# A change to a kernel

A Trainium2 kernel in Tile for eight cores. Each change is traced through the code before it is run; then its result is given, and at the end why.

## The inputs

From the reference program:

~~~python
kernel_name = 'mk_prb_d2_jaxref_r8_bd7df1'
~~~

The reference program's inputs, by name, type and shape, before any split over the cores:

~~~text
L0_attn_x: bfloat16 [8, 256, 128]
L0_attn_Wq: bfloat16 [128, 128]
L0_attn_bq: bfloat16 [128]
L0_attn_Wk: bfloat16 [128, 128]
L0_attn_bk: bfloat16 [128]
L0_attn_Wv: bfloat16 [128, 128]
L0_attn_bv: bfloat16 [128]
L0_attn_Wo: bfloat16 [128, 128]
L0_attn_bo: bfloat16 [128]
L0_ffn_Wr: bfloat16 [128, 8]
L0_ffn_W1: bfloat16 [8, 128, 512]
L0_ffn_b1: bfloat16 [8, 512]
L0_ffn_W2: bfloat16 [8, 512, 128]
L0_ffn_b2: bfloat16 [8, 128]
L1_attn_Wq: bfloat16 [128, 128]
L1_attn_bq: bfloat16 [128]
L1_attn_Wk: bfloat16 [128, 32]
L1_attn_bk: bfloat16 [32]
L1_attn_Wv: bfloat16 [128, 32]
L1_attn_bv: bfloat16 [32]
L1_attn_Wo: bfloat16 [128, 128]
L1_attn_bo: bfloat16 [128]
L1_ffn_ln_scale: bfloat16 [128]
L1_ffn_ln_bias: bfloat16 [128]
L1_ffn_router_w: bfloat16 [8, 128]
L1_ffn_router_b: bfloat16 [8]
L1_ffn_up_w: bfloat16 [8, 512, 128]
L1_ffn_up_b: bfloat16 [8, 512]
L1_ffn_down_w: bfloat16 [8, 128, 512]
L1_ffn_down_b: bfloat16 [8, 128]
~~~

## The kernel

This version passes the check below.

~~~python
import ml_dtypes
import numpy as np
from concourse import mybir
P = 128
F32 = mybir.dt.float32
BF = mybir.dt.bfloat16
ACT = mybir.ActivationFunctionType
ALU = mybir.AluOpType
AX = mybir.AxisListType
ET = mybir.EngineType
SHARD = ("core_a", "core_b", "hbm")
CAP = 40
SCALE = float(1.0 / np.sqrt(8.0))
def input_shard_spec():
    return {
        "L0_attn_x": (SHARD, None, None),
        "L1_ffn_up_w": (SHARD, None, None),
        "L1_ffn_down_w": (SHARD, None, None),
        "L1_ffn_up_b": (SHARD, None),
    }
def _const_a():
    k = np.arange(P)[:, None]
    q = np.arange(P)[None, :]
    ident = (k == q).astype(np.float32)
    tri = (k < q).astype(np.float32) - 512.0 * ident
    iota = np.broadcast_to(np.arange(CAP)[None, :], (P, CAP)).astype(np.float32)
    hm = np.stack([((np.arange(P) // 8) % 4 == i).astype(np.float32) for i in range(4)], axis=1)
    return np.concatenate([ident, tri, iota, hm], axis=1).astype(ml_dtypes.bfloat16)
def _const_blk(n, m):
    return np.kron(np.eye(n), np.ones((1, m))).astype(ml_dtypes.bfloat16)
def _const_8():
    k = np.arange(8)[:, None]
    pairm = (np.arange(512)[None, :] // P == k // 2)
    par = (np.arange(P)[None, :] // 64 == k % 2)
    hmt = ((np.arange(P)[None, :] // 8) % 4 == k)
    blk4 = (np.arange(512)[None, :] // P == k)
    return np.concatenate([_const_blk(8, CAP), pairm, par, hmt, blk4], axis=1).astype(ml_dtypes.bfloat16)
def _const_masks():
    p = np.arange(P)[:, None]
    n = np.arange(4 * P)[None, :] // P
    return np.concatenate([(p // 8) % 4 == n, p // 32 == n, p <= np.arange(P)[None, :]], axis=1).astype(ml_dtypes.bfloat16)
def _const_f32():
    inv = 1.0 / 10000.0 ** (np.arange(0, 8, 2, dtype=np.float32) / 8)
    ang = np.arange(256, dtype=np.float32)[None, :] * inv[:, None]
    cos, sin = np.cos(ang), np.sin(ang)
    ta = np.concatenate([cos, -cos], axis=0)
    tb = np.concatenate([-sin, sin], axis=0)
    return np.concatenate([np.tile(ta, (16, 1)), np.tile(tb, (16, 1))], axis=1).astype(np.float32)
def kernel(tc, ins, outs):
    nc = tc.nc
    out = outs[0]
    from contextlib import ExitStack
    with ExitStack() as ctx:
        w = ctx.enter_context(tc.sbuf_pool(name="w", bufs=1))
        sb = ctx.enter_context(tc.sbuf_pool(name="sb", bufs=2))
        ps2 = ctx.enter_context(tc.psum_pool(name="ps2", bufs=1))
        ps1 = ctx.enter_context(tc.psum_pool(name="ps1", bufs=1))
        sh = ctx.enter_context(tc.sbuf_pool(name="sh", bufs=4))
        w3 = ctx.enter_context(tc.sbuf_pool(name="w3", bufs=1))
        psa = ctx.enter_context(tc.psum_pool(name="psa", bufs=1))
        def T(shape, dt, name):
            return w.tile(shape, dt, name=name)
        bturn = [0]
        def big():
            bturn[0] ^= 1
            return ps2.tile([P, 1024], F32, name="big", tag="b%d" % bturn[0])
        turn = [0]
        def one(dt=F32, slot=None):
            if slot is None:
                slot = turn[0]
                turn[0] = (slot + 1) % 3
            return (psa if slot == 3 else ps1).tile([P, 512 if dt == F32 else 1024], dt, name="one_f" if dt == F32 else "one_b",
                                                    tag="acc" if slot == 3 else "c%d" % slot)
        mm = nc.tensor.matmul
        V, A, G = nc.vector, nc.scalar, nc.gpsimd
        ctx.enter_context(tc.manual_schedule(engines={ET.PE, ET.DVE, ET.Activation, ET.Pool, ET.SP}))
        def load(key, shape, view, eng):
            t = T(shape, BF, key)
            eng.dma_start(out=t[:], in_=view)
            return t
        def row(key, n, eng):
            return load(key, [1, n], ins[key][:].rearrange("(o n) -> o n", o=1), eng)
        def mat(key, n, eng):
            return load(key, [P, n], ins[key][:, :], eng)
        S = nc.sync
        x_sb = load("x_sb", [P, 2, P], ins["L0_attn_x"][0].rearrange("(i p) c -> p i c", p=P), S)
        ca = T([P, 2 * P + CAP + 4], BF, "ca")
        A.dma_start(out=ca[:], in_=nc.inline_tensor(_const_a(), name="cad")[:])
        ident, tri, iota = ca[:, 0:P], ca[:, P:2 * P], ca[:, 2 * P:2 * P + CAP]
        wq0 = mat("L0_attn_Wq", P, S)
        wr0 = mat("L0_ffn_Wr", 8, A)
        c8 = T([8, 8 * CAP + 512 + P + P + 512], BF, "c8")
        G.dma_start(out=c8[:], in_=nc.inline_tensor(_const_8(), name="cbd")[:])
        blk8, pairm, par = c8[:, 0:8 * CAP], c8[:, 8 * CAP:8 * CAP + 512], c8[:, 8 * CAP + 512:8 * CAP + 640]
        hmt, blk4 = c8[0:4, 8 * CAP + 640:8 * CAP + 768], c8[0:4, 8 * CAP + 768:]
        bq0 = load("L0_attn_bq", [4, P], ins["L0_attn_bq"][:].rearrange("(o n) -> o n", o=1).to_broadcast([4, P]), G)
        wk0 = mat("L0_attn_Wk", P, G)
        b1 = load("L0_ffn_b1", [8, 512], ins["L0_ffn_b1"][:, :], S)
        w1 = load("L0_ffn_W1", [P, 8, 512], ins["L0_ffn_W1"][:].rearrange("e c h -> c e h"), S)
        wv0 = mat("L0_attn_Wv", P, S)
        bv0 = load("L0_attn_bv", [P, P], ins["L0_attn_bv"][:].rearrange("(o n) -> o n", o=1).to_broadcast([P, P]), S)
        b2 = load("L0_ffn_b2", [8, P], ins["L0_ffn_b2"][:, :], S)
        w2 = load("L0_ffn_W2", [P, 8, 4, P], ins["L0_ffn_W2"][:].rearrange("e (p j) c -> p e j c", j=4), S)
        wcat = T([P, 200], BF, "wcat")
        brow = T([1, 192], BF, "brow")
        LW = (("q", 0, P), ("k", P, 32), ("v", 160, 32))
        for nm, c0, n in LW:
            S.dma_start(out=wcat[:, c0:c0 + n], in_=ins["L1_attn_W" + nm][:, :])
        bo0 = load("L0_attn_bo", [P, P], ins["L0_attn_bo"][:].rearrange("(o n) -> o n", o=1).to_broadcast([P, P]), S)
        upn = load("L1_ffn_up_w", [P, 4, P], ins["L1_ffn_up_w"][0].rearrange("(j p) h -> p j h", p=P), S)
        wo0 = mat("L0_attn_Wo", P, S)
        dnn = load("L1_ffn_down_w", [P, 512], ins["L1_ffn_down_w"][0], S)
        for nm, c0, n in LW:
            S.dma_start(out=brow[:, c0:c0 + n], in_=ins["L1_attn_b" + nm][:].rearrange("(o n) -> o n", o=1))
        rb = row("L1_ffn_router_b", 8, S)
        upb = load("L1_ffn_up_b", [P, 4], ins["L1_ffn_up_b"][0].rearrange("(j p) -> p j", p=P), S)
        cf = T([P, 2, 256], F32, "cf")
        S.dma_start(out=cf[:].rearrange("p a t -> p (a t)"), in_=nc.inline_tensor(_const_f32(), name="cfd")[:])
        wo1 = mat("L1_attn_Wo", P, S)
        bo1 = load("L1_attn_bo", [P, P], ins["L1_attn_bo"][:].rearrange("(o n) -> o n", o=1).to_broadcast([P, P]), S)
        msk = T([P, 9, P], BF, "msk")
        S.dma_start(out=msk[:].rearrange("p a q -> p (a q)"), in_=nc.inline_tensor(_const_masks(), name="cmd")[:])
        hmx, gmx, cm = msk[:, 0:4], msk[:, 4:8], msk[:, 8]
        dnb = load("L1_ffn_down_b", [8, P], ins["L1_ffn_down_b"][:, :], S)
        wu = T([P, 512], BF, "wu")
        V.memset(wu[:], 0.0)
        wqm = T([P, 4, P], BF, "wqm")
        V.memset(wqm[:], 0.0)
        mean = T([P, P], BF, "mean")
        V.memset(mean[:], 1.0 / P)
        ones = T([1, 256], BF, "ones")
        V.memset(ones[:], 1.0)
        half = T([P, 4], F32, "half")
        V.memset(half[:], -0.5)
        onesf = T([P, P], BF, "onesf")
        V.memset(onesf[:], 1.0)
        hT = T([P, 32 * CAP + 64], BF, "hT")
        V.memset(hT[:, 32 * CAP:], 0.0)
        va0 = T([P, 2, 16, 9], BF, "va0")
        V.memset(va0[:], 1.0)
        va1 = T([P, 2, 4, 9], BF, "va1")
        V.memset(va1[:], 1.0)
        dg = T([P, 2, 8, 64], BF, "dg")
        kms = [T([P, 4, 256], BF, "km%d" % i) for i in range(2)]
        V.memset(kms[0][:], 0.0)
        warm = one(slot=3)
        def fill(n, cols=512, t=None):
            t = warm if t is None else t
            for _ in range(n):
                mm(t[:, 0:cols], lhsT=wu[:, 0:P], rhs=wu[:, 0:cols], start=True, stop=True)
        fill(5)
        def stats(src, mv, i):
            st = sb.tile([P, 6], F32, name="bnst")
            V.bn_stats(out=st[:], in_=src)
            V.bn_aggr(out=mv[:, i, :], in_=st[:])
        def rsqrt(dst, src):
            n = src.shape[-1]
            t = sb.tile([P, n], F32, name="rsq%d" % n)
            V.tensor_scalar(out=t[:], in0=src, scalar1=1e-5, scalar2=None, op0=ALU.add)
            G.tensor_tensor(out=dst, in0=t[:], in1=half[:, 0:n], op=ALU.pow)
        rcs = T([P, 2, 2, 16], F32, "rcs")
        class Attn:
            def __init__(s, nm, kT, qx, va, nrep):
                s.nm, s.kT, s.qx, s.va, s.nrep = nm, kT, qx, va, nrep
                s.kt = lambda r, kt: s.kT[r, kt * P:(kt + 1) * P]
                s.km = kms[int(nm[1])]
                s.pT = T([P, 3, 4, 4, P], BF, nm + "pT")
                s.c = T([P, 2, P], BF, nm + "ctx")
                s.cT = T([P, 256], BF, nm + "ctxT")
                s.rc = rcs[:, int(nm[1])]
                s.blocks = [(0, 0), (1, 1), (0, 1)]
                s.cp = {}
            def scores(s, b, half, sel=True):
                kt, qt = s.blocks[b]
                p = big()
                for gg in range(2):
                    g = 2 * half + gg
                    r = slice(32 * g, 32 * g + 32)
                    if b == 0 or (b, half, s.nm) == (2, 1, "a0"):
                        mm(p[:, gg * 512:(gg + 1) * 512], lhsT=s.kt(r, kt), rhs=s.qx[r, qt], start=True, stop=True)
                    else:
                        mm(p[:, gg * 512:(gg + 1) * 512], lhsT=s.km[:, g, kt * P:(kt + 1) * P], rhs=s.qx[:, qt], start=True, stop=True)
                s.exp(b, half, p, sel)
            def exp(s, b, half, p, sel=True):
                kt, qt = s.blocks[b]
                pv = s.pT[:, b, 2 * half:2 * half + 2, :, :].rearrange("p g i q -> p (g i q)")
                A.activation(out=pv, in_=p[:], func=ACT.Exp, scale=SCALE)
                if sel:
                    s.select(b, half)
            def select(s, b, half):
                kt, qt = s.blocks[b]
                if kt == qt:
                    p4 = s.pT[:, b, 2 * half:2 * half + 2, :, :].rearrange("p g i q -> p (g i) q")
                    G.affine_select(out=p4, in_=p4, pattern=[[0, 8], [1, P]], base=0, channel_multiplier=-1,
                                    compare_op=ALU.is_ge, fill=0.0)
            def select_v(s, b, half):
                p4 = s.pT[:, b, 2 * half:2 * half + 2, :, :].rearrange("p g i q -> p (g i) q")
                V.tensor_tensor(out=p4, in0=p4, in1=cm.unsqueeze(1).to_broadcast([P, 8, P]), op=ALU.mult)
            def pv(s, b, half, slot=None):
                kt, qt = s.blocks[b]
                bl = [x for x, (k_, q_) in enumerate(s.blocks) if q_ == qt]
                if b == bl[0] and half == 0:
                    s.cp[qt] = one(slot=slot)
                cp = s.cp[qt]
                for h in range(8 * half, 8 * half + 8):
                    mm(cp[:, h * 9:(h + 1) * 9], lhsT=s.pT[:, b, h // 4, h % 4, :], rhs=s.va[:, kt, h // s.nrep, :],
                       start=(b == bl[0] and h == 0), stop=(b == bl[-1]), skip_group_check=True)
            def exact(s, maskq, negs):
                neg = w3.tile([P, 2, 16], F32, name=s.nm + "neg")
                for g in range(4):
                    r = slice(32 * g, 32 * g + 32)
                    for qt in range(2):
                        nk = (qt + 1) * P
                        p = big()
                        for i in range(4):
                            for kt in range(qt + 1):
                                c0 = i * nk + kt * P
                                mm(p[:, c0:c0 + P], lhsT=s.qx[r, qt, i, :], rhs=s.kt(r, kt), start=(c0 % 512 == 0), stop=(kt < qt),
                                   skip_group_check=True)
                        for i in range(4):
                            c0 = i * nk + qt * P
                            mm(p[:, c0:c0 + P], lhsT=ident, rhs=maskq, start=False, stop=True, skip_group_check=True)
                        V.tensor_reduce(out=neg[:, qt, 4 * g:4 * g + 4], in_=p[:, 0:4 * nk].rearrange("p (i k) -> p i k", i=4),
                                        axis=AX.X, op=ALU.max, negate=True)
                V.tensor_copy(out=negs[:, 0], in_=neg[:])
                V.tensor_tensor(out=negs[:, 1], in0=neg[:], in1=negs[:, 0], op=ALU.subtract)
                for b, (kt, qt) in enumerate(s.blocks):
                    for half in range(2):
                        p = big()
                        for gg in range(2):
                            g = 2 * half + gg
                            r = slice(32 * g, 32 * g + 32)
                            mm(p[:, gg * 512:(gg + 1) * 512], lhsT=s.kt(r, kt), rhs=s.qx[r, qt], start=True, stop=False,
                               skip_group_check=True)
                            for i in range(4):
                                for t in range(2):
                                    mm(p[:, gg * 512 + i * P:gg * 512 + (i + 1) * P],
                                       lhsT=negs[:, t, qt, 4 * g + i:4 * g + i + 1].to_broadcast([P, P]), rhs=ident,
                                       start=False, stop=(t == 1), skip_group_check=True)
                        s.exp(b, half, p)
                for b in range(3):
                    for half in range(2):
                        s.pv(b, half)
                    if b != 1:
                        s.norm(s.blocks[b][1])
                for qt in range(2):
                    s.transp(qt)
            def norm(s, qt):
                c3 = s.cp[qt][:, 0:144].rearrange("p (h d) -> p h d", d=9)
                V.reciprocal(out=s.rc[:, qt, :], in_=c3[:, :, 8])
                V.tensor_tensor(out=s.c[:, qt, :].rearrange("p (h d) -> p h d", d=8), in0=c3[:, :, 0:8],
                                in1=s.rc[:, qt, :].unsqueeze(2).to_broadcast([P, 16, 8]), op=ALU.mult)
            def transp(s, qt, slot=None, copy=None):
                p = one(BF, slot)
                nc.tensor.transpose(p[:, 0:P], s.c[:, qt, :], ident)
                (copy or V.tensor_copy)(out=s.cT[:, qt * P:(qt + 1) * P], in_=p[:, 0:P])
        def top2_bufs(nm):
            return T([P, 2, 8], F32, nm + "mx"), T([P, 2, 8], BF, nm + "m"), T([P, 2, 8], F32, nm + "e")
        upf = T([P, 4, P], BF, "upf")
        mv0 = T([P, 2, 2], F32, "mv0")
        r0 = T([P, 2], F32, "r0")
        st0 = T([P, 2, 6], F32, "st0")
        ve0 = T([P, 2], F32, "ve0")
        for i in range(2):
            V.bn_stats(out=st0[:, i, :], in_=x_sb[:, i, :])
        for i in range(2):
            V.bn_aggr(out=mv0[:, i, :], in_=st0[:, i, :])
        for i in range(2):
            V.tensor_scalar(out=ve0[:, i:i + 1], in0=mv0[:, i, 1:2], scalar1=1e-5, scalar2=None, op0=ALU.add)
            G.tensor_tensor(out=r0[:, i:i + 1], in0=ve0[:, i:i + 1], in1=half[:, 0:1], op=ALU.pow)
        G.memset(dg[:], 0.0)
        rw = load("L1_ffn_router_w", [8, P], ins["L1_ffn_router_w"][:, :], G)
        lns = load("L1_ffn_ln_scale", [P, 1], ins["L1_ffn_ln_scale"][:].rearrange("(p o) -> p o", o=1), G)
        lnb = load("L1_ffn_ln_bias", [P, 1], ins["L1_ffn_ln_bias"][:].rearrange("(p o) -> p o", o=1), G)
        rebase = T([P, P], BF, "rebase")
        xn1 = T([P, 2, P], BF, "xn1")
        a = wqm[:]
        V.tensor_copy(out=type(a)(tensor=a.tensor, offset=a.offset, ap=[a.ap[0], [P + 8, 4], [32, 4], [1, 8]]),
                      in_=wq0[:].rearrange("c (g h d) -> c h g d", g=4, h=4))
        bqm = T([4, P], BF, "bqm")
        V.tensor_tensor(out=bqm[:], in0=bq0[:], in1=hmt, op=ALU.mult)
        px = one(BF, 0)
        for i in range(2):
            nc.tensor.transpose(px[:, i * P:(i + 1) * P], x_sb[:, i, :], ident)
        xT = T([P, 256], BF, "xT")
        A.copy(out=xT[:], in_=px[:, 0:256])
        fill(1)
        pc = one(slot=1)
        mm(pc[:, 0:8], lhsT=mean[:], rhs=wr0[:], start=True, stop=True)
        qks = [big(), big()]
        mm(qks[0][:, 0:512], lhsT=bqm[:], rhs=blk4, start=True, stop=False, skip_group_check=True)
        fill(1, 256)
        xn = T([P, 2, P], BF, "xn0")
        xnT = T([P, 256], BF, "xnT")
        kT0 = T([P, 256], BF, "kT0")
        qx0 = T([P, 2, 4, P], BF, "qx0")
        a0 = Attn("a0", kT0, qx0, va0, 1)
        wrc = T([P, 8], F32, "wrc")
        V.tensor_tensor(out=wrc[:], in0=wr0[:], in1=pc[:, 0:8], op=ALU.subtract)
        V.tensor_scalar(out=xn[:, 0, :], in0=x_sb[:, 0, :], scalar1=mv0[:, 0, 0:1], scalar2=r0[:, 0:1],
                        op0=ALU.subtract, op1=ALU.mult)
        wrh = T([P, 2, 8], BF, "wrh")
        V.tensor_copy(out=wrh[:, 0, :], in_=wrc[:])
        V.tensor_scalar(out=xn[:, 1, :], in0=x_sb[:, 1, :], scalar1=mv0[:, 1, 0:1], scalar2=r0[:, 1:2],
                        op0=ALU.subtract, op1=ALU.mult)
        pn = [one(BF, 2), one(BF, 1)]
        for i in range(2):
            ti = slice(i * P, (i + 1) * P)
            nc.tensor.transpose(pn[i][:, 0:P], xn[:, i, :], ident)
            V.tensor_copy(out=xnT[:, ti].bitcast(F32), in_=pn[i][:, 0:P].bitcast(F32))
            if i == 0:
                V.tensor_tensor(out=wrh[:, 1, :], in0=wrc[:], in1=wrh[:, 0, :], op=ALU.subtract)
                fill(1, 256)
        lp = one(slot=0)
        for i in range(2):
            ti = slice(i * P, (i + 1) * P)
            qk = qks[i]
            mm(qk[:, 512:512 + P], lhsT=wk0[:], rhs=xnT[:, ti], start=True, stop=True)
            for h in range(4):
                mm(qk[:, h * P:(h + 1) * P], lhsT=wqm[:, h, :], rhs=xnT[:, ti], start=False, stop=True, skip_group_check=True)
            if i == 0:
                mm(qks[1][:, 0:512], lhsT=bqm[:], rhs=blk4, start=True, stop=False, skip_group_check=True)
                for ii in range(2):
                    for t in range(2):
                        mm(lp[:, ii * 8:(ii + 1) * 8], lhsT=xT[:, ii * P:(ii + 1) * P], rhs=wrh[:, t, :],
                           start=(ii == 0 and t == 0), stop=(t == 1), skip_group_check=True)
        lp3 = lp[:, 0:16].rearrange("p (i e) -> p i e", i=2)
        V.tensor_copy(out=kT0[:, 0:P], in_=qks[0][:, 512:512 + P])
        A.copy(out=qx0[:, 0].rearrange("p h t -> p (h t)"), in_=qks[0][:, 0:512])
        fill(2)
        mx0, m0, e0 = top2_bufs("t0")
        for i in range(2):
            V.max(out=mx0[:, i, :], in_=lp3[:, i, :])
        V.tensor_tensor(out=m0[:], in0=lp3, in1=mx0[:, :, 1:2].to_broadcast([P, 2, 8]), op=ALU.is_ge)
        V.tensor_copy(out=kT0[:, P:256], in_=qks[1][:, 512:512 + P])
        pp = one(slot=2)
        mm(pp[:, 0:8], lhsT=tri, rhs=m0[:, 0, :], start=True, stop=True, skip_group_check=True)
        mm(pp[:, 8:16], lhsT=onesf[:], rhs=m0[:, 0, :], start=False, stop=False, skip_group_check=True)
        mm(pp[:, 8:16], lhsT=tri, rhs=m0[:, 1, :], start=False, stop=True, skip_group_check=True)
        for g in range(4):
            r = slice(32 * g, 32 * g + 32)
            G.tensor_copy(out=a0.km[r, g], in_=kT0[r])
        A.copy(out=qx0[:, 1].rearrange("p h t -> p (h t)"), in_=qks[1][:, 0:512])
        a0.scores(0, 0)
        dl0 = T([P, 2, 8], F32, "dl0")
        V.tensor_tensor(out=dl0[:], in0=lp3, in1=mx0[:, :, 0:1].to_broadcast([P, 2, 8]), op=ALU.subtract)
        dd = T([P, 16, CAP], BF, "dd")
        V.scalar_tensor_tensor(out=dd[:], in0=pp[:, 0:16].unsqueeze(2).to_broadcast([P, 16, CAP]), scalar=512.0,
                               in1=iota.unsqueeze(1).to_broadcast([P, 16, CAP]), op0=ALU.add, op1=ALU.is_equal)
        V.tensor_tensor(out=dl0[:], in0=dl0[:], in1=r0[:].unsqueeze(2).to_broadcast([P, 2, 8]), op=ALU.mult)
        A.activation(out=e0[:], in_=dl0[:], func=ACT.Exp)
        a0.scores(0, 1)
        vp = one(slot=3)
        for i in range(2):
            mm(vp[:, i * P:(i + 1) * P], lhsT=xnT[:, i * P:(i + 1) * P], rhs=wv0[:], start=(i == 0), stop=True, skip_group_check=True)
        bp = one(slot=1)
        for i in range(2):
            mm(bp[:, 0:8 * CAP], lhsT=xn[:, i, :], rhs=dd[:, 8 * i:8 * i + 8].rearrange("p e c -> p (e c)"),
               start=(i == 0), stop=(i == 1))
        bufT = T([P, 8, CAP], BF, "bufT")
        V.tensor_copy(out=bufT[:].rearrange("p e c -> p (e c)"), in_=bp[:, 0:8 * CAP])
        sm0 = T([P, 2], F32, "sm0")
        V.tensor_reduce(out=sm0[:], in_=e0[:], axis=AX.X, op=ALU.add)
        V.reciprocal(out=sm0[:], in_=sm0[:])
        g0 = T([P, 2, 8], BF, "g0")
        V.tensor_tensor(out=g0[:], in0=e0[:], in1=sm0[:].unsqueeze(2).to_broadcast([P, 2, 8]), op=ALU.mult)
        def hcol(e, j):
            e0_ = (e // 3) * 3
            ne = min(3, 8 - e0_)
            return (e0_ * 4 + j * ne + (e - e0_)) * CAP
        def up0_bias(eg, slot):
            ne, e0_ = len(eg), eg[0]
            hp = one(slot=slot)
            for j in range(4):
                mm(hp[:, j * ne * CAP:(j + 1) * ne * CAP], lhsT=b1[:, j::4], rhs=blk8[:, e0_ * CAP:(e0_ + ne) * CAP],
                   start=(j == 0), stop=False, skip_group_check=True)
            return hp
        def up0(eg, hp):
            base = hcol(eg[0], 0)
            for e in eg:
                for j in range(4):
                    c0 = hcol(e, j) - base
                    mm(hp[:, c0:c0 + CAP], lhsT=w1[:, e, j::4], rhs=bufT[:, e, :], start=False, stop=True, skip_group_check=True)
        def relu0(eg, hp):
            base, n = hcol(eg[0], 0), len(eg) * 4 * CAP
            V.tensor_scalar(out=hT[:, base:base + n], in0=hp[:, 0:n], scalar1=0.0, scalar2=None, op0=ALU.max)
        def y0_mm(pr):
            for j in range(4):
                for o in range(2):
                    c0 = hcol(2 * pr + o, j)
                    mm(yp[64 * o:64 * o + 64, pr * P:(pr + 1) * P], lhsT=hT[:, c0:c0 + 64], rhs=w2[:, 2 * pr + o, j, :],
                       start=False, stop=(j == 3), skip_group_check=True)
        GR = (range(0, 3), range(3, 6), range(6, 8))
        hp0 = up0_bias(GR[0], 2)
        b2x = T([8, 4, P], BF, "b2x")
        V.tensor_tensor(out=b2x[:], in0=b2[:].unsqueeze(1).to_broadcast([8, 4, P]), in1=pairm.rearrange("k (r c) -> k r c", r=4),
                        op=ALU.mult)
        a0.scores(1, 0)
        up0(GR[0], hp0)
        relu0(GR[0], hp0)
        V.tensor_tensor(out=dg[:, :, :, 0:CAP], in0=dd[:].rearrange("p (i e) c -> p i e c", i=2),
                        in1=g0[:].unsqueeze(3).to_broadcast([P, 2, 8, CAP]), op=ALU.mult)
        a0.scores(1, 1)
        hp1 = up0_bias(GR[1], 0)
        up0(GR[1], hp1)
        relu0(GR[1], hp1)
        V.tensor_tensor(out=va0[:, :, :, 0:8], in0=vp[:, 0:256].rearrange("p (i h d) -> p i h d", i=2, d=8),
                        in1=bv0[:].rearrange("p (h d) -> p h d", d=8).unsqueeze(1).to_broadcast([P, 2, 16, 8]), op=ALU.add)
        a0.scores(2, 0)
        hp2 = up0_bias(GR[2], 1)
        yp = one(slot=2)
        mm(yp[:], lhsT=par, rhs=b2x[:].rearrange("k r c -> k (r c)"), start=True, stop=False, skip_group_check=True)
        up0(GR[2], hp2)
        relu0(GR[2], hp2)
        a0.scores(2, 1)
        y0_mm(0)
        G.tensor_copy(out=rebase[:], in_=ident)
        G.tensor_scalar(out=rebase[0:1, :], in0=ident[0:1, :], scalar1=-1.0, scalar2=None, op0=ALU.add)
        G.memset(xn1[:, :, 0:1], 1.0)
        xf = T([P, 2, P], F32, "xf")
        x0 = T([P, 2, 2, P], BF, "x0")
        G.tensor_tensor(out=xf[:], in0=x_sb[:], in1=bo0[:].unsqueeze(1).to_broadcast([P, 2, P]), op=ALU.add)
        G.tensor_copy(out=x0[:, 0], in_=xf[:])
        G.tensor_tensor(out=x0[:, 1], in0=xf[:], in1=x0[:, 0], op=ALU.subtract)
        a0.pv(0, 0, 1)
        a0.pv(0, 1)
        rp = one(BF, 3)
        nc.tensor.transpose(rp[:, 0:8], rw[:], ident[0:8, 0:8])
        rwT = T([P, 8], BF, "rwT")
        V.tensor_copy(out=rwT[:], in_=rp[:, 0:8])
        lnsf = T([P, 1], F32, "lnsf")
        V.tensor_copy(out=lnsf[:], in_=lns[:])
        V.tensor_scalar(out=wcat[:, 192:200], in0=rp[:, 0:8], scalar1=lnsf[:], scalar2=None, op0=ALU.mult)
        tp = one(BF, 0)
        for i in range(2):
            for pr in range(4):
                k = i * 4 + pr
                nc.tensor.transpose(tp[:, k * P:(k + 1) * P], dg[:, i, 2 * pr:2 * pr + 2, :].rearrange("p e c -> p (e c)"), ident)
        dgT = T([P, 2, 4, P], BF, "dgT")
        A.copy(out=dgT[:].rearrange("p i k t -> p (i k t)").bitcast(F32), in_=tp[:].bitcast(F32))
        nup = T([P, 4], F32, "nup")
        V.tensor_scalar(out=nup[:], in0=upn[:, :, 0], scalar1=-1.0, scalar2=None, op0=ALU.mult)
        for pr in range(1, 3):
            y0_mm(pr)
        a0.norm(0)
        y0_mm(3)
        y0 = T([P, 4, P], BF, "y0")
        A.copy(out=y0[:].rearrange("p k c -> p (k c)"), in_=yp[:])
        for j in range(4):
            A.activation(out=upf[:, j, :], in_=upn[:, j, :], func=ACT.Identity, bias=nup[:, j:j + 1])
        A.copy(out=upf[:, :, 0:1], in_=upb[:].unsqueeze(2))
        wt = big()
        mm(wt[:, 0:200], lhsT=rebase[:], rhs=wcat[:], start=True, stop=False, skip_group_check=True)
        mm(wt[:, 0:192], lhsT=ident[0:1, :], rhs=brow[:], start=False, stop=True, skip_group_check=True)
        a0.transp(0, 3)
        acc_b = big()
        accs = [one(slot=1)[:, 0:P], acc_b[:, 0:P]]
        def acc0(i):
            for t in range(2):
                mm(accs[i], lhsT=ident, rhs=x0[:, t, i, :], start=(t == 0), stop=False)
        acc0(0)
        x1 = T([P, 2, P], F32, "x1")
        mv1 = T([P, 2, 2], F32, "mv1")
        r1 = T([P, 2], F32, "r1")
        st1 = T([P, 2, 6], F32, "st1")
        ve1 = T([P, 2], F32, "ve1")
        def acc_y(i):
            for pr in range(4):
                mm(accs[i], lhsT=dgT[:, i, pr, :], rhs=y0[:, pr, :], start=False, stop=False)
        def acc_w(i):
            mm(accs[i], lhsT=a0.cT[:, i * P:(i + 1) * P], rhs=wo0[:], start=False, stop=True)
        def ln1(i):
            V.bn_aggr(out=mv1[:, i, :], in_=st1[:, i, :])
            V.tensor_scalar(out=ve1[:, i:i + 1], in0=mv1[:, i, 1:2], scalar1=1e-5, scalar2=None, op0=ALU.add)
            G.tensor_tensor(out=r1[:, i:i + 1], in0=ve1[:, i:i + 1], in1=half[:, 0:1], op=ALU.pow)
        wab = T([P, 2, 2, P], BF, "wab")
        wvr = T([P, 40], BF, "wvr")
        def wab_copy(s_, ab):
            a = wt[:, s_ * P:(s_ + 1) * P]
            two = [1, 2] if ab == 0 else [-1, 2]
            dims = [[8, 16], two, [2, 4]] if s_ == 0 else [[8, 4], [0, 4], two, [2, 4]]
            src = type(a)(tensor=a.tensor, offset=a.offset + ab, ap=[a.ap[0]] + dims)
            d = wab[:, ab, s_, :]
            d = d.rearrange("c (h t f) -> c h t f", t=2, f=4) if s_ == 0 else d.rearrange("c (g i t f) -> c g i t f", g=4, i=4, t=2)
            V.tensor_copy(out=d, in_=src)
        x1T = T([P, 256], BF, "x1T")
        qk1 = T([P, 2, 2, P], BF, "qk1")
        qx1 = T([P, 2, 4, P], BF, "qx1")
        a1 = Attn("a1", None, qx1, va1, 4)
        a1.kt = lambda r, kt: qk1[r, kt, 1, :]
        AB = ((0, 0), (0, 1), (1, 0), (1, 1))
        v2 = T([P, 2], F32, "v2")
        r2 = T([P, 2], F32, "r2")
        def router1_r2():
            G.tensor_tensor(out=v2[:], in0=r1[:], in1=r1[:], op=ALU.mult)
            G.tensor_tensor(out=v2[:], in0=v2[:], in1=mv1[:, :, 1], op=ALU.mult)
            G.tensor_scalar(out=v2[:], in0=v2[:], scalar1=1e-5, scalar2=None, op0=ALU.add)
            G.tensor_tensor(out=r2[:], in0=v2[:], in1=half[:, 0:2], op=ALU.pow)
        def xn_1(i):
            V.tensor_scalar(out=xn1[:, i, 1:P], in0=accs[i][:, 1:P], scalar1=mv1[:, i, 0:1], scalar2=r1[:, i:i + 1],
                            op0=ALU.subtract, op1=ALU.mult)
        def tr_1(i, slot):
            p = one(BF, slot)
            nc.tensor.transpose(p[:, 0:P], xn1[:, i, :], ident)
            A.copy(out=x1T[:, i * P:(i + 1) * P].bitcast(F32), in_=p[:, 0:P].bitcast(F32))
        def rot_mm(i, dst):
            for n, (ab, s_) in enumerate(AB):
                mm(dst[:, n * P:(n + 1) * P], lhsT=wab[:, ab, s_, :], rhs=x1T[:, i * P:(i + 1) * P], start=(n == 0), stop=True,
                   skip_group_check=True)
        def rotate(i, src, mid=None):
            t_ = sb.tile([P, 2, 2, P], F32, name="rot")
            s4 = src.rearrange("p (a s t) -> p a s t", a=2, s=2)
            if i == 0:
                V.tensor_tensor(out=t_[:], in0=s4, in1=cf[:, :, i * P:(i + 1) * P].unsqueeze(2).to_broadcast([P, 2, 2, P]), op=ALU.mult)
            else:
                for s_ in range(2):
                    V.tensor_tensor(out=t_[:, :, s_], in0=s4[:, :, s_], in1=cf[:, :, i * P:(i + 1) * P], op=ALU.mult)
            if mid is not None:
                mid()
            if i == 0:
                V.tensor_tensor(out=qk1[:, i, 0], in0=t_[:, 0, 0], in1=t_[:, 1, 0], op=ALU.add)
                G.tensor_tensor(out=qk1[:, i, 1], in0=t_[:, 0, 1], in1=t_[:, 1, 1], op=ALU.add)
            else:
                for s_ in range(2):
                    V.tensor_tensor(out=qk1[:, i, s_], in0=t_[:, 0, s_], in1=t_[:, 1, s_], op=ALU.add)
            V.tensor_tensor(out=qx1[:, i], in0=qk1[:, i, 0, :].unsqueeze(1).to_broadcast([P, 4, P]), in1=hmx, op=ALU.mult)
        def group_keys1(i):
            V.tensor_tensor(out=a1.km[:, :, i * P:(i + 1) * P], in0=qk1[:, i, 1, :].unsqueeze(1).to_broadcast([P, 4, P]), in1=gmx,
                            op=ALU.mult)
        x1p = T([P, 2, P], F32, "x1p")
        def perm(dst, src, ts=(0, 1)):
            for t in ts:
                for i in range(2):
                    S.dma_start(out=dst[64 * t:64 * t + 64, i], in_=src[i::2, t])
        def layer1_v(slot=None):
            vp1 = one(slot=slot)
            for i in range(2):
                mm(vp1[:, i * 32:(i + 1) * 32], lhsT=x1T[:, i * P:(i + 1) * P], rhs=wvr[:, 0:32], start=(i == 0), stop=True,
                   skip_group_check=True)
            V.tensor_copy(out=va1[:, :, :, 0:8], in_=vp1[:, 0:64].rearrange("p (i h d) -> p i h d", i=2, d=8))
        def router1_mm(slot=None):
            lp1 = one(slot=slot)
            for i in range(2):
                mm(lp1[:, i * 8:(i + 1) * 8], lhsT=x1T[:, i * P:(i + 1) * P], rhs=wvr[:, 32:40], start=(i == 0), stop=True, skip_group_check=True)
            return lp1
        acc_y(0)
        acc_w(0)
        wab_copy(0, 0)
        wab_copy(0, 1)
        V.bn_stats(out=st1[:, 0, :], in_=accs[0])
        wab_copy(1, 0)
        ln1(0)
        wab_copy(1, 1)
        a0.pv(1, 0, 0)
        a0.pv(1, 1)
        a0.pv(2, 0)
        a0.pv(2, 1)
        mine = T([P, 1024], BF, "mine")
        every = T([P, 8, 1024], BF, "every")
        sends = ExitStack()
        cc = sends.enter_context(tc.collective(replica_groups=[list(range(8))], shared_outs=[every[:]], sems=1))
        a0.norm(1)
        V.tensor_copy(out=wvr[:], in_=wt[:, 160:200])
        xn_1(0)
        acc0(1)
        acc_y(1)
        fw1 = one(slot=2)
        fill(1, 512, fw1)
        a0.transp(1, 3, A.copy)
        kc = T([P, 8], F32, "kc")
        mm(fw1[:, 0:8], lhsT=lnb[:].to_broadcast([P, P]), rhs=rwT[:], start=True, stop=False, skip_group_check=True)
        mm(fw1[:, 0:8], lhsT=ones[:, 0:P], rhs=rb[:], start=False, stop=True, skip_group_check=True)
        V.tensor_copy(out=kc[:], in_=fw1[:, 0:8])
        tr_1(0, 0)
        A.copy(out=x1[:, 0, :], in_=accs[0])
        perm(x1p[:], x1[:], (0,))
        acc_w(1)
        V.bn_stats(out=st1[:, 1, :], in_=accs[1])
        ln1(1)
        rph = [one(slot=0), None]
        rot_mm(0, rph[0])
        pt = one(BF, 2)
        for j in range(4):
            nc.tensor.transpose(pt[:, j * P:(j + 1) * P], upf[:, j, :], ident)
            nc.tensor.transpose(pt[:, 512 + j * P:512 + (j + 1) * P], dnn[:, j * P:(j + 1) * P], ident)
        A.copy(out=mine[:].bitcast(F32), in_=pt[:].bitcast(F32))
        fillt = big()
        fill(3, 512, fillt)
        def mid():
            xn_1(1)
        rph[1] = one(slot=1)
        rotate(0, rph[0], mid)
        inc = cc.remote_dma_broadcast_einops(every[:], mine[:], remote_sem=cc.sems[0], repeat="R p f -> S p R f")
        cc.wait_inc(cc.sems[0], inc, acquire=[every[:]])
        sends.close()
        group_keys1(0)
        tr_1(1, 3)
        A.copy(out=x1[:, 1, :], in_=accs[1])
        perm(x1p[:], x1[:], (1,))
        rot_mm(1, rph[1])
        router1_r2()
        a1.scores(0, 0)
        a1.scores(0, 1, False)
        fillt2 = one(slot=2)
        fill(4, 512, fillt2)
        rotate(1, rph[1])
        group_keys1(1)
        layer1_v(3)
        lp1 = router1_mm(0)
        lg1 = T([P, 2, 8], F32, "lg1")
        dl1 = T([P, 2, 8], F32, "dl1")
        sm1 = T([P, 2], F32, "sm1")
        g1 = T([P, 2, 8], F32, "g1")
        g1p = T([P, 2, 8], F32, "g1p")
        g1b = T([P, 2, 8], BF, "g1b")
        mx1, m1, e1 = top2_bufs("t1")
        def router1(lp1):
            for i in range(2):
                V.scalar_tensor_tensor(out=lg1[:, i, :], in0=lp1[:, i * 8:(i + 1) * 8], scalar=r2[:, i:i + 1], in1=kc[:],
                                       op0=ALU.mult, op1=ALU.add)
            for i in range(2):
                V.max(out=mx1[:, i, :], in_=lg1[:, i, :])
            V.tensor_tensor(out=dl1[:], in0=lg1[:], in1=mx1[:, :, 0:1].to_broadcast([P, 2, 8]), op=ALU.subtract)
            V.tensor_tensor(out=m1[:], in0=lg1[:], in1=mx1[:, :, 1:2].to_broadcast([P, 2, 8]), op=ALU.is_ge)
            A.activation(out=e1[:], in_=dl1[:], func=ACT.Exp)
        def gates1():
            V.tensor_tensor(out=e1[:], in0=e1[:], in1=m1[:], op=ALU.mult)
            V.tensor_reduce(out=sm1[:], in_=e1[:], axis=AX.X, op=ALU.add)
            V.reciprocal(out=sm1[:], in_=sm1[:])
            V.tensor_tensor(out=g1[:], in0=e1[:], in1=sm1[:].unsqueeze(2).to_broadcast([P, 2, 8]), op=ALU.mult)
            perm(g1p[:], g1[:])
            V.tensor_copy(out=g1b[:], in_=g1[:])
        gT = T([8, 256], BF, "gT")
        def finish1_g(slot=None):
            gp = one(BF, slot)
            for i in range(2):
                nc.tensor.transpose(gp[0:8, i * P:(i + 1) * P], g1b[:, i, :], ident)
            V.tensor_copy(out=gT[:], in_=gp[0:8, 0:256])
        def finish1_a(slot=None):
            acc1 = one(slot=slot)
            for i in range(2):
                mm(acc1[:, i * P:(i + 1) * P], lhsT=gT[:, i::2], rhs=dnb[:], start=(i == 0), stop=False, skip_group_check=True)
            return acc1
        def finish1_b(acc1):
            for i in range(2):
                mm(acc1[:, i * P:(i + 1) * P], lhsT=a1.cT[:, i::2], rhs=wo1[:], start=False, stop=True, skip_group_check=True)
            V.tensor_tensor(out=x2[:].rearrange("p i c -> p (i c)"), in0=acc1[:, 0:256], in1=x1p[:].rearrange("p i c -> p (i c)"), op=ALU.add)
        def add_bo1():
            G.tensor_tensor(out=x1p[:], in0=x1p[:], in1=bo1[:].unsqueeze(1).to_broadcast([P, 2, P]), op=ALU.add)
        x2 = T([P, 2, P], F32, "x2")
        xo = T([P, 2, P], BF, "xo")
        a1.scores(2, 0)
        router1(lp1)
        a1.select_v(0, 1)
        a1.scores(1, 0)
        gates1()
        a1.pv(0, 0, 1)
        a1.scores(1, 1, False)
        a1.pv(0, 1)
        a1.norm(0)
        a1.scores(2, 1)
        a1.select_v(1, 1)
        finish1_g(0)
        flag = T([1, 1], mybir.dt.int32, "flag")
        def check():
            ok = T([P, 2, 2, 16], F32, "ok")
            okb = T([P, 1], BF, "okb")
            V.tensor_scalar(out=ok[:], in0=rcs[:], scalar1=1e-25, scalar2=None, op0=ALU.is_ge)
            V.scalar_tensor_tensor(out=ok[:], in0=rcs[:], scalar=1e25, in1=ok[:], op0=ALU.is_le, op1=ALU.mult)
            V.tensor_reduce(out=okb[:], in_=ok[:].rearrange("p a b h -> p (a b h)"), axis=AX.X, op=ALU.min)
            return okb
        def set_flag(okb, fp):
            mm(fp, lhsT=okb[:], rhs=onesf[:, 0:1], start=False, stop=True, skip_group_check=True)
            V.tensor_scalar(out=flag[:], in0=fp, scalar1=127.5, scalar2=None, op0=ALU.is_lt)
        def read_flag():
            return nc.values_load(flag[0:1, 0:1], engines=[ET.PE, ET.DVE, ET.Activation, ET.Pool, ET.SP], min_val=0, max_val=1,
                                  skip_runtime_bounds_check_because="the flag is a comparison: 0 or 1")
        h1s = {}
        def up1(e, slots=None):
            h1s[e] = sh.tile([P, 4, 256], BF, name="h1")
            hps = [big()] if slots is None else [one(slot=k) for k in slots]
            n = len(hps)
            for k in range(n):
                for j in range(4 // n):
                    jj = k * (4 // n) + j
                    mm(hps[k][:, j * 256:(j + 1) * 256], lhsT=every[:, e, jj * P:(jj + 1) * P], rhs=x1T[:], start=True, stop=True)
                A.activation(out=h1s[e][:, k * (4 // n):(k + 1) * (4 // n)].rearrange("p j t -> p (j t)"), in_=hps[k][:], func=ACT.Gelu)
        def down1_mm(e):
            h1 = h1s[e]
            if e == 0:
                y = one(slot=3)
                ys, yps = [y, y], [y[:, 0:P], y[:, P:2 * P]]
            else:
                ys = [one(slot=(2, 0)[e % 2]), one(slot=(3, 1)[e % 2])]
                yps = [y[:, 0:P] for y in ys]
            for i in range(2):
                for j in range(4):
                    mm(yps[i], lhsT=h1[:, j, i::2], rhs=every[:, e, 512 + j * P:512 + (j + 1) * P],
                       start=(j == 0 and (i == 0 or e > 0)), stop=(j == 3), skip_group_check=True)
            return ys, yps
        def down1(e, between=None, done=None):
            ys, yps = down1_mm(e) if done is None else done
            if between is not None:
                between(ys)
            for i in range(2):
                dst = xo if e == 7 else x2
                V.scalar_tensor_tensor(out=dst[:, i, :], in0=yps[i], scalar=g1p[:, i, e:e + 1],
                                       in1=x2[:, i, :], op0=ALU.mult, op1=ALU.add)
        a1.transp(0, 2)
        up1(0)
        a1.pv(1, 0, 3)
        a1.pv(2, 0)
        a1.pv(1, 1)
        a1.pv(2, 1)
        acc1 = finish1_a(2)
        add_bo1()
        a1.norm(1)
        okb = check()
        up1(1)
        a1.transp(1, 3)
        up1(2, (0, 1))
        finish1_b(acc1)
        up1(3)
        d0 = down1_mm(0)
        set_flag(okb, d0[0][0][0:1, 256:257])
        up1(4)
        down1(0, done=d0)
        down1(1)
        down1(2)
        up1(5)
        down1(3)
        up1(6)
        down1(4)
        up1(7)
        down1(5)
        down1(6)
        bad = []
        down1(7, lambda ys: bad.append(read_flag()))
        with tc.If(bad[0] != 0, preferred_fallthrough_block=False):
            maskq = w3.tile([P, P], BF, name="maskq")
            G.memset(maskq[:], 0.0)
            G.affine_select(out=maskq[:], in_=maskq[:], pattern=[[-1, P]], base=0, channel_multiplier=1,
                            compare_op=ALU.is_ge, fill=-1e30)
            negs = w3.tile([P, 2, 2, 16], BF, name="negs")
            a0.exact(maskq[:], negs)
            ac = one()
            for i in range(2):
                dst = ac[:, i * P:(i + 1) * P]
                for t in range(2):
                    mm(dst, lhsT=ident, rhs=x0[:, t, i, :], start=(i == 0 and t == 0), stop=False, skip_group_check=True)
                for pr in range(4):
                    mm(dst, lhsT=dgT[:, i, pr, :], rhs=y0[:, pr, :], start=False, stop=False, skip_group_check=True)
                mm(dst, lhsT=a0.cT[:, i * P:(i + 1) * P], rhs=wo0[:], start=False, stop=True, skip_group_check=True)
            V.tensor_copy(out=x1[:].rearrange("p i c -> p (i c)"), in_=ac[:, 0:256])
            for i in range(2):
                stats(x1[:, i, :], mv1, i)
            rsqrt(r1[:], mv1[:, :, 1])
            pn1 = one(BF)
            for i in range(2):
                V.tensor_scalar(out=xn1[:, i, 1:P], in0=x1[:, i, 1:P], scalar1=mv1[:, i, 0:1], scalar2=r1[:, i:i + 1],
                                op0=ALU.subtract, op1=ALU.mult)
                nc.tensor.transpose(pn1[:, i * P:(i + 1) * P], xn1[:, i, :], ident)
            V.tensor_copy(out=x1T[:], in_=pn1[:, 0:256])
            for i in range(2):
                ti = slice(i * P, (i + 1) * P)
                p = one()
                rot_mm(i, p)
                rotate(i, p)
            layer1_v()
            a1.exact(maskq[:], negs)
            router1_r2()
            lgp = router1_mm()
            router1(lgp)
            gates1()
            perm(x1p[:], x1[:])
            add_bo1()
            finish1_g()
            finish1_b(finish1_a())
            for e in range(8):
                up1(e)
                down1(e)
        allx = T([P, 8, 256], BF, "allx")
        H = [slice(32 * n, 32 * n + 32) for n in range(4)]
        with tc.collective(replica_groups=[list(range(8))], shared_outs=[allx[:]], sems=4) as cc:
            inc = [cc.remote_dma_broadcast_einops(allx[h], xo[h].rearrange("p i c -> p (i c)"), remote_sem=cc.sems[n],
                                                  repeat="R p f -> S p R f") for n, h in enumerate(H)]
            for n, h in enumerate(H):
                cc.wait_inc(cc.sems[n], inc[n], acquire=[allx[h]])
        for n, h in enumerate(H):
            (nc.sync, nc.scalar)[n % 2].dma_start(out=out[:].rearrange("r (p i) c -> p r (i c)", i=2)[h], in_=allx[h])
~~~

## The check

Each version is built for the chip and then run in the instruction-level simulator with its race detector on. The run must end, and the outputs must be finite and agree with the reference within bounds. A version can fail by a data race, a semaphore race, a deadlock, NaN or inf, wrong values, a read of memory that it has not written, or a refusal by the build. The simulator fills memory that was never written with NaN and refuses most reads of bytes that still belong to an earlier tile. Tile gives a tile its slot at its first write; tiles of one tag take their slots in the order in which the code first writes them, while other ready work may be reordered; a deadlock over slots is found when the kernel is built.

## Change 1, to the kernel above

~~~diff
--- before.py
+++ after.py
@@ -414,16 +414,14 @@
         relu0(GR[2], hp2)
         a0.scores(2, 1)
         y0_mm(0)
-        G.tensor_copy(out=rebase[:], in_=ident)
-        G.tensor_scalar(out=rebase[0:1, :], in0=ident[0:1, :], scalar1=-1.0, scalar2=None, op0=ALU.add)
-        G.memset(xn1[:, :, 0:1], 1.0)
         xf = T([P, 2, P], F32, "xf")
         x0 = T([P, 2, 2, P], BF, "x0")
         G.tensor_tensor(out=xf[:], in0=x_sb[:], in1=bo0[:].unsqueeze(1).to_broadcast([P, 2, P]), op=ALU.add)
         G.tensor_copy(out=x0[:, 0], in_=xf[:])
         G.tensor_tensor(out=x0[:, 1], in0=xf[:], in1=x0[:, 0], op=ALU.subtract)
-        a0.pv(0, 0, 1)
-        a0.pv(0, 1)
+        G.tensor_copy(out=rebase[:], in_=ident)
+        G.tensor_scalar(out=rebase[0:1, :], in0=ident[0:1, :], scalar1=-1.0, scalar2=None, op0=ALU.add)
+        G.memset(xn1[:, :, 0:1], 1.0)
         rp = one(BF, 3)
         nc.tensor.transpose(rp[:, 0:8], rw[:], ident[0:8, 0:8])
         rwT = T([P, 8], BF, "rwT")
@@ -431,34 +429,36 @@
         lnsf = T([P, 1], F32, "lnsf")
         V.tensor_copy(out=lnsf[:], in_=lns[:])
         V.tensor_scalar(out=wcat[:, 192:200], in0=rp[:, 0:8], scalar1=lnsf[:], scalar2=None, op0=ALU.mult)
-        tp = one(BF, 0)
-        for i in range(2):
-            for pr in range(4):
-                k = i * 4 + pr
-                nc.tensor.transpose(tp[:, k * P:(k + 1) * P], dg[:, i, 2 * pr:2 * pr + 2, :].rearrange("p e c -> p (e c)"), ident)
-        dgT = T([P, 2, 4, P], BF, "dgT")
-        A.copy(out=dgT[:].rearrange("p i k t -> p (i k t)").bitcast(F32), in_=tp[:].bitcast(F32))
         nup = T([P, 4], F32, "nup")
         V.tensor_scalar(out=nup[:], in0=upn[:, :, 0], scalar1=-1.0, scalar2=None, op0=ALU.mult)
-        for pr in range(1, 3):
+        a0.pv(0, 0, 1)
+        a0.pv(0, 1)
+        a0.norm(0)
+        for pr in range(1, 4):
             y0_mm(pr)
-        a0.norm(0)
-        y0_mm(3)
         y0 = T([P, 4, P], BF, "y0")
         A.copy(out=y0[:].rearrange("p k c -> p (k c)"), in_=yp[:])
-        for j in range(4):
-            A.activation(out=upf[:, j, :], in_=upn[:, j, :], func=ACT.Identity, bias=nup[:, j:j + 1])
-        A.copy(out=upf[:, :, 0:1], in_=upb[:].unsqueeze(2))
+        dgT = T([P, 2, 4, P], BF, "dgT")
+        def dg_transp(i, slot, copy):
+            tp = one(BF, slot)
+            for pr in range(4):
+                nc.tensor.transpose(tp[:, pr * P:(pr + 1) * P], dg[:, i, 2 * pr:2 * pr + 2, :].rearrange("p e c -> p (e c)"), ident)
+            copy(out=dgT[:, i].rearrange("p k t -> p (k t)").bitcast(F32), in_=tp[:, 0:512].bitcast(F32))
+        dg_transp(0, 0, V.tensor_copy)
+        a0.transp(0, 3)
         wt = big()
-        mm(wt[:, 0:200], lhsT=rebase[:], rhs=wcat[:], start=True, stop=False, skip_group_check=True)
-        mm(wt[:, 0:192], lhsT=ident[0:1, :], rhs=brow[:], start=False, stop=True, skip_group_check=True)
-        a0.transp(0, 3)
         acc_b = big()
         accs = [one(slot=1)[:, 0:P], acc_b[:, 0:P]]
         def acc0(i):
             for t in range(2):
                 mm(accs[i], lhsT=ident, rhs=x0[:, t, i, :], start=(t == 0), stop=False)
         acc0(0)
+        mm(wt[:, 0:200], lhsT=rebase[:], rhs=wcat[:], start=True, stop=False, skip_group_check=True)
+        mm(wt[:, 0:192], lhsT=ident[0:1, :], rhs=brow[:], start=False, stop=True, skip_group_check=True)
+        dg_transp(1, 2, A.copy)
+        for j in range(4):
+            A.activation(out=upf[:, j, :], in_=upn[:, j, :], func=ACT.Identity, bias=nup[:, j:j + 1])
+        A.copy(out=upf[:, :, 0:1], in_=upb[:].unsqueeze(2))
         x1 = T([P, 2, P], F32, "x1")
         mv1 = T([P, 2, 2], F32, "mv1")
         r1 = T([P, 2], F32, "r1")
~~~

### Trace

1. Hunks in the diff's order.
 - Pool queue: the `rebase` copy, its row-0 edit and the `xn1[:, :, 0:1]` memset move behind `xf` and both `x0` writes.
 - `a0.pv(0, 0, 1)` and `a0.pv(0, 1)` (tag c1) move behind the `rp` work (tag acc) and `nup`.
 - The single 8-block `tp` (tag c0) and its ScalarE copy go. `dg_transp(i, slot, copy)` does 4 blocks per half: i=0 in c0 copied by VectorE, i=1 in c2 copied by ScalarE.
 - `a0.norm(0)` precedes `y0_mm(1..3)`; the `y0` copy precedes both `dgT` copies.
 - The two `wt` matmuls (tag b1) move behind `acc0(0)`; the `upf` activations move behind the second `dgT` copy.

2. Tag c1. Tiles in code order are `hp2` (`up0_bias(GR[2], 1)`), then `cp[0]`, then `accs[0]`. `hp2` is last read by `relu0(GR[2], hp2)`, traced before the diff. `cp[0]` is last read by `a0.norm(0)` on VectorE, traced ahead of `one(slot=1)`. PE's first write of `accs[0]` is in `acc0(0)` and for its slot needs only that norm, whose inputs are PE work earlier in the queue. No cycle here.

3. Tag c0. The tiles are `hp1`, then `tp` for i=0, then `cp[1]` from `a0.pv(1, 0, 0)`. `hp1` ends at `relu0(GR[1], hp1)`. `tp` ends at the VectorE copy, which stands after `norm(0)` and before the cT copy. Question: can VectorE be stuck in front of that copy on something PE does later? Ahead of it are `rwT`, `lnsf`, the wcat product, `nup` and the norm; their inputs are `rp`, DMAs and `cp[0]`, and the PE inputs all precede the dg transposes. It closes.

4. Tag c2 is the new use. The tiles are `hp0`, `yp`, `tp` for i=1, then `fw1`. `yp` must be finished when `dg_transp(1, 2, A.copy)` first writes. Its last writer is `y0_mm(3)` and its only reader is `A.copy(out=y0[:]..., in_=yp[:])`, both traced earlier. PE waits for that ScalarE copy; the copy waits for `y0_mm(3)`, already past on PE. `fw1` is first written by `fill(1, 512, fw1)` after `acc_y(1)`, which itself reads `dgT[:, 1]`, so the ScalarE copy is already needed there. No wait turns backwards.

5. Tag acc. The tiles are `vp`, `rp`, the `transp(0, 3)` tile, then `transp(1, 3)`. `vp` is read by the va0 add before `scores(2, 0)`; `rp` by two VectorE instructions before `norm(0)`. `a0.transp(0, 3)` reads `s.c[:, 0]`, written by the norm above it. This order is sound.

6. The two-bank tiles. The toggle gives `qks` b1, b0; the six a0 scores b1, b0, b1, b0, b1, b0; `wt` b1; `acc_b` b0. `big()` is still called for `wt` first and `acc_b` second. `wt` overwrites the `scores(2, 0)` tile, whose `exp` on ScalarE is well ahead. Writing `wt` after `acc0(0)` concerns two tags, so no first-write order within a tag changes. All `one` calls in the diff give a slot, so `turn` is the same later on.

7. Operands of the split copy. `tp` is [128, 1024] bf16, one 2 KiB bank. Blocks pr=0..3 write columns 0-127 up to 384-511; the copy reads `tp[:, 0:512]`, 256 fp32 words, every one written. The destination `dgT[:, i]` is 4 x 128 = 512 bf16 = 256 fp32, starting at element 0 or 512, so 4-byte aligned. Every 128-element run is even, so the pairwise word writes of a 2-byte transpose fall in place. Both VectorE and ScalarE may read PSUM, and one PSUM input is allowed.

8. Does the fp32 view harm the bits on VectorE? `dgT` is sparse along tokens, so a zero high half with a nonzero low half forms an fp32 subnormal. The removed line put the same words through ScalarE; VectorE is new for this sparse data, while `xnT` used it on dense data. The Trainium skill's page on DVE scalar operands and raw bits says an fp32 ADD on raw patterns is exact through the subnormals, which means the fp32 ALU does not flush them. A plain fp32-to-fp32 copy should then carry the words whole. A small residue of doubt remains about NaN patterns, but gate values are finite and at most about 1, so no such exponent appears.

9. Readers of `dgT`. `acc_y(0)` reads `dgT[:, 0, pr, :]`, written by VectorE; `acc_y(1)` reads the ScalarE half. Both copies are traced before `acc_y(0)`, and Tile tracks the dependencies per tile access. The `tc.If` branch reads both halves later. The name `dgT` is bound before use, and `dg_transp` keeps its own `tp`.

10. Moved Pool work. `rebase` is read by the first `wt` matmul, traced after its two writes. `xn1` column 0 is read by `tr_1(0, 0)`, much later. `x0` is read by `acc0(0)`. All operands are SBUF, so the rule in the Trainium skill's PSUM page that GpSimd cannot touch PSUM is kept. The second `rebase` write touches only partition 0, and Tile orders it after the copy.

11. Accumulation bits. The new transposes clear bits only in their own banks (c0, c2). Open groups across them are `accs[0]` in c1, from `acc0(0)` through `dg_transp(1)`, and `wt`, which is complete by then. `yp` in c2 gets no further matmul after `y0_mm(3)`. No open sum loses its bits.

12. ScalarE order is now y0, dgT half 1, four `upf` activations, then the `upb` column. `nup` is produced on VectorE ahead of `norm(0)`; `upf` is read by the `pt` transposes far below. Nothing ScalarE waits for sits on PE behind something waiting for `upf`.

13. Weighing: no fault was found. The riskiest new access is the i=1 transposes into c2 over `yp`, closed by the `y0` copy standing earlier on ScalarE; second is the VectorE word copy of sparse data, closed by step 8. The forecast is a pass.

Verdict before the run: it passes the check (chance of passing: 94 in 100).

### Result

The version passed the check.

## Why change 1 passed

A near version deadlocked:

~~~text
concourse.bass_interp.DeadlockException: Deadlock detected!
Tile big_609 (needed by I-610, InstMatmult from kernel.py::150) is waiting for a slot of tag 'b1' of pool 'ps2' (bufs=1); all of that tag's slots are held by big_479.
If the tiles on a line above must be live at the same time, raise bufs= for their tag or give some of them another tag.
Core 0, ins I-611, InstMatmult from kernel.py::150 deadlocked waiting for instruction I-610, InstMatmult from kernel.py::150 to start in instruction I-611
Core 0, ins I-612, InstMatmult from kernel.py::150 deadlocked waiting for instruction I-611, InstMatmult from kernel.py::150 to start in instruction I-612
[cut]
~~~

From that version to this one:

~~~diff
--- before.py
+++ after.py
@@ -447,6 +447,6 @@
         dg_transp(0, 0, V.tensor_copy)
         a0.transp(0, 3)
+        wt = big()
         acc_b = big()
-        wt = big()
         accs = [one(slot=1)[:, 0:P], acc_b[:, 0:P]]
         def acc0(i):
~~~

One place where it can break is which two-bank tag `acc_b` gets. `big()` alternates tags, so with `wt = big()` ahead of `acc_b = big()`, `wt` is b1, `acc_b` is b0, and the next call, `fillt = big()`, is b1. The readers of `wt` (`wab_copy` and the `wvr` copy) stand before `fill(3, 512, fillt)`, so b1 is free by then. `acc_b`'s successor in b0 is the tile of `a1.scores(0, 0)`, issued after `A.copy(out=x1[:, 1, :], in_=accs[1])`.

The near version swaps the calls, so `acc_b` takes b1 ahead of `fillt`. The message's big_609 is `fillt`: line 150, which I-610, I-611 and I-612 share, is the `mm` inside `fill`, and `fill(3, 512, fillt)` is the only fill into a tile named big. big_479 is `acc_b`, the b1 tile just before it in code order. Its last reader is that `A.copy`, which on ScalarE follows the copy in `tr_1(1, 3)`. That copy needs a transpose which PE issues after the fills, so PE waits on itself. The rule is in the code (the toggle, fixed engine order) and in the message: bufs=1, one live tile per tag.

The trace in hindsight. The forecast was right. Step 6 decided it: it recounted the toggle to `wt` b1 and `acc_b` b0 and noted that the call order was kept. It stopped at the tiles that came before, though: it did not follow b1 to `fillt`, where the near version fails, or b0 to `a1.scores(0, 0)`, and the weighing ranked c2 as the riskiest place. Step 8 rested on inference: the cited raw-bit statement concerns an ADD, not a plain copy. The pass settles that VectorE copy for the simulator only; on a chip, not run. The pass also bears out the slot chains of steps 2 to 5.

To carry over. When allocations from an alternating single-slot helper are moved or swapped, recount the tag of each tile and follow it to the next tile of that tag. Check that the old tile's last reader does not depend on work queued behind the new tile's first write.
